# A change to a kernel

A Trainium2 kernel in raw Bass. Each change is traced through the code before it is run; then its result is given, and at the end why.

## The inputs

The reference program's inputs, by name, type and shape:

~~~text
L0_attn_a_x: float32 [4, 1024, 128]
L0_attn_a_Wq: float32 [128, 128]
L0_attn_a_Wk: float32 [128, 128]
L0_attn_a_Wv: float32 [128, 128]
L0_attn_a_Wo: float32 [128, 128]
L0_attn_b_Wq: float32 [128, 128]
L0_attn_b_bq: float32 [128]
L0_attn_b_Wk: float32 [128, 128]
L0_attn_b_bk: float32 [128]
L0_attn_b_Wv: float32 [128, 128]
L0_attn_b_bv: float32 [128]
L0_attn_b_Wa: float32 [16, 128]
L0_attn_b_ba: float32 [16]
L0_attn_b_Wb: float32 [16, 128]
L0_attn_b_bb: float32 [16]
L0_attn_b_conv_q: float32 [128, 1, 4]
L0_attn_b_conv_k: float32 [128, 1, 4]
L0_attn_b_conv_v: float32 [128, 1, 4]
L0_attn_b_Wo: float32 [128, 128]
L0_attn_b_bo: float32 [128]
L0_ffn_gate_w: float32 [128, 8]
L0_ffn_w1: float32 [8, 128, 256]
L0_ffn_w2: float32 [8, 256, 128]
L0_ffn_w3: float32 [8, 128, 256]
~~~

## The kernel

This version passes the check below. Parts that the changes do not touch are left out, as marked.

~~~python
from contextlib import ExitStack
import concourse.bass as bass
from concourse import mybir
F32 = mybir.dt.float32
BF16 = mybir.dt.bfloat16
ALU = mybir.AluOpType
ACT = mybir.ActivationFunctionType
AX = mybir.AxisListType
P = 128
H = 16
D = P // H
B = 4
S = 1024
N = B * S
NT = N // P
# ... lines 16 to 28 left out
E, F = 8, 256
# ... lines 30 to 34 left out
    def done(self, ins):
        ins.then_inc(self.sem, 1)
        self.n = self.n + 1
        self.eng.wait_ge(self.sem, self.n)
# ... lines 39 to 78 left out
def load_and_turn_weights(nc, g, ins):
    with ExitStack() as ctx:
# ... lines 81 to 96 left out
        s_chain = m.sem("chain")
# ... lines 98 to 120 left out
        def _(pool):
# ... lines 122 to 127 left out
            pool.affine_select(out=g.ident[:, :], in_=g.ident[:, :], compare_op=ALU.not_equal, fill=1.0,
                               base=0, pattern=[[-1, P]], channel_multiplier=1).then_inc(s_id, 1)
            for d in range(D):
                for i, w in enumerate([D / (D - 1), 1.0 / (D - 1)]):
                    v = g.varsel[:, i, 32 * i:32 * i + H]
                    pool.wait_ge(s_sel, 2 * d + i)
                    pool.affine_select(out=v, in_=v, compare_op=ALU.not_equal, fill=w, base=-H * d,
                                       pattern=[[-1, H]], channel_multiplier=1).then_inc(s_sel, 1)
# ... lines 136 to 144 left out
        def _(dve):
# ... lines 146 to 157 left out
            chain.done(dve.tensor_tensor(g.wT[:, 0:2, :].rearrange("p w (d h) -> p w h d", h=H), qk,
                                         headmean[:, :, :].unsqueeze(3).to_broadcast([P, 2, H, D]), ALU.subtract))
# ... lines 160 to 176 left out
        s_chain = m.sem("chain")
# ... lines 178 to 377 left out
def attend(nc, g, scr):
    with ExitStack() as ctx:
# ... lines 380 to 592 left out
        def _(dve):
# ... lines 594 to 600 left out
            def normalise(b, s, half):
# ... lines 602 to 607 left out
                dve.tensor_tensor(out, comb[half][:, :, :, 0:D],
                                  rsum[:, half, :, :].unsqueeze(3).to_broadcast([P, CT, GH, D]),
# ... lines 610 to 727 left out
PAIRS = E * (E - 1) // 2
ROW0 = [i * (E - 1) - i * (i - 1) // 2 for i in range(E)]
NPASS = 2 * NT + PAIRS - 1
COL_W, COL_ID, COL_ZERO, ROW = P, P + E, P + 12, 144
# ... lines 732 to 737 left out
def two_loads(nc, where, engine):
    _, values = nc.values_load_multi_w_load_instructions(
        where, engines=[engine], min_val=0, max_val=max(NT * ROW, E * WE),
        skip_runtime_bounds_check_because="the plan is made of counts that the shapes bound")
    return values
def bounded(nc, value, low, high):
    return nc.s_assert_within(value, low, high,
                              skip_runtime_bounds_check_because="the plan is made of counts that the shapes bound")
def part_of(tile):
    return max(i for i in range(len(PARTS)) if PARTS[i] <= tile)
def moe(nc, g, ins, scr, phase, layer, norm_next, out=None):
    with ExitStack() as ctx:
        m = Mem(nc, ctx, phase)
        wall = g.w_all[:, :, :].rearrange("p e f -> p (e f)")
        xr = m.sb("xr", [P, NT, ROW])
# ... lines 753 to 774 left out
        both = m.sb("both", [P, NT, E])
        carry = m.sb("carry", [P, PAIRS, NT + 1])
        member = m.sb("member", [P, PAIRS, NT + 1])
        place = m.sb("place", [P, PAIRS, NT + 1])
        picked = m.sb("picked", [P, PAIRS, NT])
        chosen = m.sb("chosen", [P, PAIRS])
        ends = m.sb("ends", [P, PAIRS])
        base = m.sb("base", [P, PAIRS])
        slot_f = m.sb("slot_f", [P, NT])
        lead = m.sb("lead", [P, NT])
        gap = m.sb("gap", [P, 2, NT])
        tanh = m.sb("tanh", [P, 2, NT])
        weight = m.sb("weight", [P, 2, NT])
        part = m.sb("part", [P, 2, NT, E])
        upper = m.sb("upper", [P, PAIRS])
        lower = m.sb("lower", [P, PAIRS])
        meets = m.sb("meets", [P, PAIRS])
        hits = m.sb("hits", [P, E, PAIRS])
        needed = m.sb("needed", [P, E])
        local = m.sb("local", [P, E])
        prefix = m.sb("prefix", [P, 1])
        upto = m.sb("upto", [P, E])
        turn_of = m.sb("turn_of", [P, E, P], BF16)
        w_f = m.sb("w_f", [1, NPASS])
        c_f = m.sb("c_f", [1, NPASS])
        row_at = m.sb("row_at", [1, NPASS], mybir.dt.int32)
        w_at = m.sb("w_at", [1, NPASS], mybir.dt.int32)
        pe_at = m.sb("pe_at", [1, NPASS, 2], mybir.dt.int32)
        dve_at = m.sb("dve_at", [1, NPASS, 2], mybir.dt.int32)
        slot = m.sb("slot", [P, NT], mybir.dt.uint32)
        ids = m.sb("ids", [P, NT, 2], mybir.dt.uint32)
        xs = m.sb("xs", [P, NT, ROW])
        xs_flat = xs[:, :, :].rearrange("p t o -> p (t o)")
        xgT = m.sb("xgT", [P, NT * P])
        wbuf = m.sb("wbuf", [P, 3, 2 * F])
        gate = m.sb("gate", [P, 3, F])
        hT = m.sb("hT", [P, 3, MF * P])
        y = m.sb("y", [P, NT * P])
        ps_p = m.ps("ps_p", [P, CH])
        ps_g = m.ps("ps_g", [P, CH])
        ps_up = [m.ps(f"ps_up{i}", [P, 2 * F]) for i in range(3)]
        ps_y = [m.ps(f"ps_y{i}", [P, CH]) for i in range(2)]
        s_kept = m.sem("x_kept")
        s_eps = m.sem("eps")
        s_var = m.sem("var")
        s_std = m.sem("std")
        s_nmr = m.sem("scales")
        s_xn = m.sem("xn")
        s_tables = m.sem("tables")
        s_incid = m.sem("incidence")
        s_earlier = m.sem("earlier")
        s_carry = m.sem("carry")
        s_clear = m.sem("cleared")
        s_chain = m.sem("route_chain")
        s_chosen = m.sem("chosen")
        s_pos = m.sem("positions")
        s_count = m.sem("tile_counts")
        s_prefix = m.sem("tile_prefix")
        s_turns = m.sem("pass_turns")
        s_passes = m.sem("passes")
        s_plan = m.sem("plan")
        s_gap = m.sem("gap")
        s_tanh = m.sem("tanh")
        s_weight = m.sem("weights_in_rows")
        s_ids = m.sem("ids_set")
        s_slot = m.sem("slots")
        s_scat, s_back = g.s_scat, g.s_back
        s_load = m.sems("tiles_loaded", len(PARTS) - 1)
        s_rid = m.sem("row_ids_loaded")
        s_gturn = m.sem("rows_turned")
        s_gT = m.sem("rowsT")
        s_wb = m.sem("weights_copied")
        s_up = m.sem("up")
        s_silu = m.sem("silu")
        s_h = m.sem("h")
        s_y = m.sem("y")
        s_sum = m.sem("y_summed")
        s_home = m.sems("x_back", NT // BACK)
        block = m.block()
        before, total = ps_p[:, 0:PAIRS], ps_p[:, PAIRS:2 * PAIRS]
# ... lines 855 to 861 stand in the diff
        def pairs_of(i):
            return slice(ROW0[i], ROW0[i] + E - 1 - i)
        @block.sync
        def _(sp):
            sp.dma_start(resid_tiles, g.x[:, :, :]).then_inc(s_kept, 16)
            sp.wait_ge(s_scat, landed)
            for i, (at, end) in enumerate(zip(PARTS, PARTS[1:])):
                sp.dma_start(xs[:, at:end, :], scr.xg[at * P:end * P, :].rearrange("(t p) o -> p t o", p=P)
                             ).then_inc(s_load[i], 16)
                if i == 4:
                    sp.dma_start(ids[:, :, :], scr.xg.bitcast(mybir.dt.uint32)[:, COL_ID:COL_ID + 2].rearrange(
                        "(t p) o -> p t o", p=P)).then_inc(s_rid, 16)
            sp.wait_ge(s_back, landed)
            if norm_next:
                for i in range(NT // BACK):
                    some = slice(i * BACK, (i + 1) * BACK)
                    sp.dma_start(g.x[:, some, :], resid_tiles[:, some, :]).then_inc(s_home[i], 16)
        @block.gpsimd
        def _(pool):
            def count_up(t, **kw):
                return pool.iota(t, base=kw.get("base", 0), pattern=kw.get("pattern", [[0, 1]]),
                                 channel_multiplier=kw.get("lanes", 0), allow_small_or_imprecise_dtypes=True)
            count_up(rank[:, :], base=E, pattern=[[-1, E]]).then_inc(s_tables, 1)
            pool.memset(unit[:, :], 1.0).then_inc(s_tables, 1)
            pool.memset(earlier[:, :], 1.0).then_inc(s_earlier, 1)
# ... lines 887 to 894 stand in the diff
            pool.memset(carry[:, :, 0:1], 0.0).then_inc(s_carry, 1)
            count_up(tile_from[:, :], lanes=P).then_inc(s_tables, 1)
            count_up(tile_to[:, :], base=P, lanes=P).then_inc(s_tables, 1)
            pool.memset(incid[:, :, :], 0.0).then_inc(s_incid, 1)
            pool.wait_ge(s_incid, 1)
            for i in range(E - 1):
                pool.memset(incid[:, i, pairs_of(i)], 1.0).then_inc(s_incid, 1)
                for j, e in enumerate(range(E)[partners(i)]):
                    pool.memset(incid[:, e, ROW0[i] + j:ROW0[i] + j + 1], 1.0).then_inc(s_incid, 1)
            count_up(order[:, :], base=1, pattern=[[1, P]]).then_inc(s_tables, 1)
            count_up(exp_f[:, :], base=COL_W - COL_ZERO, pattern=[[1, E]]).then_inc(s_tables, 1)
            count_up(tile_back[:, :], base=-(NT - 1) * P, lanes=P).then_inc(s_tables, 1)
            pool.wait_ge(s_tables, 7)
            pool.tensor_copy(tile_b[:, :], tile_back[:, :]).then_inc(s_tables, 1)
            pool.tensor_copy(exp_b[:, :], exp_f[:, :]).then_inc(s_tables, 1)
            pool.memset(y[:, :], 0.0).then_inc(s_clear, 1)
            pool.wait_ge(s_ids, 2)
            pool.wait_ge(s_xn, NPIECE)
            pool.wait_ge(s_weight, 1)
            pool.wait_ge(s_slot, 1)
            for t in range(NT):
                pool.indirect_dma_start(scr.xg, bass.IndirectOffsetOnAxis(slot[:, t:t + 1], 0), xr[:, t, :],
                                        None).then_inc(s_scat, 16)
            pool.wait_ge(s_kept, 16)
            pool.wait_ge(s_rid, 16)
            for t in range(NT):
                pool.wait_ge(s_sum, min(2 * t + PAIRS + 1, NPASS))
                pool.indirect_dma_start(resid, bass.IndirectOffsetOnAxis(ids[:, t, 0:1], 0), y[:, t * P:(t + 1) * P],
                                        None, compute_op=ALU.add).then_inc(s_back, 16)
        @block.tensor
        def _(pe):
            pe.wait_ge(s_earlier, 2)
            pe.wait_ge(s_chosen, 1)
            pe.matmul(before, earlier[:, :], chosen[:, :], start=True, stop=True)
            pe.matmul(total, g.ones[:, :], chosen[:, :], start=True, stop=True).then_inc(s_pos, 1)
            pe.wait_ge(s_count, 1)
            pe.matmul(ps_prefix, earlier[:, :], local[:, E - 1:E], start=True, stop=True).then_inc(s_prefix, 1)
            pe.wait_ge(s_turns, 1)
            pe.wait_ge(s_tables, 9)
            for e in range(E):
                pe.matmul(ps_row, tile_b[:, :], turn_of[:, e, :], start=(e == 0), stop=(e == E - 1))
            for e in range(E):
                mm = pe.matmul(ps_exp, exp_b[:, e:e + 1], turn_of[:, e, :], start=(e == 0), stop=(e == E - 1))
            mm.then_inc(s_passes, 1)
            def turn_rows(j):
                pe.wait_ge(s_load[part_of(j)], 16)
                wait_used(pe, s_gT, j)
                pe.transpose(ps_g[:, j % 4 * P:(j % 4 + 1) * P], xs[:, j, 0:P], g.ident[:, :]).then_inc(s_gturn, 1)
            def up(n, row):
                pe.wait_ge(s_gT, min(n // 2 + 1, NT))
                pe.wait_ge(s_wb, n + 1)
                wait_used(pe, s_h, n - 2)
                for i in range(2 * MF):
                    mm = pe.matmul(ps_up[n % 3][:, i * P:(i + 1) * P], wbuf[:, n % 3, i * P:(i + 1) * P],
                                   xgT[:, bass.ds(row, P)], start=True, stop=True)
                mm.then_inc(s_up, 1)
            def down(n, at0):
                pe.wait_ge(s_h, n + 1)
                wait_used(pe, s_sum, n - 1)
                for i in range(MF):
                    mm = pe.matmul(ps_y[n % 2][:, 0:P], hT[:, n % 3, i * P:(i + 1) * P],
                                   wall[:, bass.ds(at0 + (2 * F + i * P), P)], start=(i == 0), stop=(i == MF - 1))
                mm.then_inc(s_y, 1)
            pe.wait_ge(g.s_experts, 16 * 3 * E)
            pe.wait_ge(s_plan, 1)
            def addresses(n):
                at = two_loads(nc, pe_at[0:1, n, :], nc.tensor.engine)
                return bounded(nc, at[0], 0, (NT - 1) * P), bounded(nc, at[1], 0, (E - 1) * WE)
            row, start = addresses(0)
            starts = {0: start}
            turn_rows(0)
            turn_rows(1)
            for n in range(NPASS):
                up(n, row)
                if n + 1 < NPASS:
                    row, starts[n + 1] = addresses(n + 1)
                if n >= 2:
                    down(n - 2, starts.pop(n - 2))
                if n % 2 == 0 and n // 2 + 2 < NT:
                    turn_rows(n // 2 + 2)
# ... lines 975 to 977 left out
        def _(act):
# ... lines 979 to 982 left out
            for q in range(NPIECE):
                for tile in range(q * PIECE, (q + 1) * PIECE):
                    op = act.activation(xr[:, tile, 0:P], g.x[:, tile, :], ACT.Identity,
                                        bias=g.nmr[:, tile:tile + 1], scale=g.rstd[:, tile:tile + 1])
                op.then_inc(s_xn, 1)
                if q == 2:
                    act.wait_ge(s_gap, 1)
                    act.activation(tanh[:, :, :], gap[:, :, :], ACT.Tanh, scale=0.5).then_inc(s_tanh, 1)
            def copy_weights(n, at0):
                act.activation(wbuf[:, n % 3, :], wall[:, bass.ds(at0, 2 * F)], ACT.Copy).then_inc(s_wb, 1)
            def start_of(n):
                return act.value_load(w_at[0:1, n:n + 1], min_val=0, max_val=(E - 1) * WE)
            def silu(n):
                act.wait_ge(s_up, n + 1)
                wait_used(act, s_h, n - 2)
                act.activation(gate[:, n % 3, :], ps_up[n % 3][:, 0:F], ACT.Silu).then_inc(s_silu, 1)
            act.wait_ge(g.s_experts, 16 * 3 * E)
            act.wait_ge(s_plan, 1)
            for n in range(3):
                copy_weights(n, start_of(n))
            for n in range(NPASS):
                if n + 3 < NPASS:
                    at0 = start_of(n + 3)
                silu(n)
                if n + 3 < NPASS:
                    copy_weights(n + 3, at0)
        @block.vector
        def _(dve):
            chain = Count(dve, s_chain)
            def also(op):
                op.then_inc(s_chain, 1)
                chain.n = chain.n + 1
            def spreads():
                stats = g.stats
                dve.memset(eps[:, :], LN_EPS).then_inc(s_eps, 1)
                also(dve.tensor_tensor(msum[:, :], stats[:, :, 1], stats[:, :, 4], ALU.add))
                chain.done(dve.tensor_tensor(mdiff[:, :], stats[:, :, 1], stats[:, :, 4], ALU.subtract))
                also(dve.tensor_tensor(m2[:, :], stats[:, :, 2], stats[:, :, 5], ALU.add))
                chain.done(dve.scalar_tensor_tensor(out=var[:, :], in0=mdiff[:, :], scalar=0.25 * P,
                                                    in1=mdiff[:, :], op0=ALU.mult, op1=ALU.mult))
                dve.tensor_tensor(var[:, :], var[:, :], m2[:, :], ALU.add).then_inc(s_var, 1)
            def scales():
                dve.wait_ge(s_std, 1)
                chain.done(dve.reciprocal(g.rstd[:, :], std[:, :]))
                dve.scalar_tensor_tensor(out=g.nmr[:, :], in0=msum[:, :], scalar=-0.5, in1=g.rstd[:, :],
                                         op0=ALU.mult, op1=ALU.mult).then_inc(s_nmr, 1)
            def find_best():
                wide = lambda a: a.unsqueeze(2).to_broadcast([P, NT, E])
                ranks = rank[:, :].unsqueeze(1).to_broadcast([P, NT, E])
                for i, src in enumerate((g.raw[:, :, :], left[:, :, :])):
                    top, idx, is_top = best[:, i, :], index[:, i, :], hot[:, i, :, :]
                    chain.done(dve.tensor_reduce(top, src, AX.X, ALU.max))
                    chain.done(dve.tensor_tensor(at[:, :, :], src, wide(top), ALU.is_equal))
                    if i == 0:
                        dve.wait_ge(s_tables, 1)
                    chain.done(dve.tensor_tensor(at[:, :, :], at[:, :, :], ranks, ALU.mult))
                    chain.done(dve.tensor_reduce(idx, at[:, :, :], AX.X, ALU.max))
                    chain.done(dve.tensor_tensor(is_top, wide(idx), ranks, ALU.is_equal))
                    if i == 0:
                        chain.done(dve.scalar_tensor_tensor(out=left[:, :, :], in0=is_top, scalar=-3e38,
                                                            in1=src, op0=ALU.mult, op1=ALU.add))
                        scales()
                chain.done(dve.tensor_tensor(lead[:, :], best[:, 0, :], best[:, 1, :], ALU.subtract))
                dve.tensor_tensor(gap[:, 0, :], lead[:, :], g.rstd[:, :], ALU.mult)
                dve.scalar_tensor_tensor(out=gap[:, 1, :], in0=lead[:, :], scalar=-1.0, in1=g.rstd[:, :],
                                         op0=ALU.mult, op1=ALU.mult).then_inc(s_gap, 1)
                chain.done(dve.tensor_tensor(both[:, :, :], hot[:, 0, :, :], hot[:, 1, :, :], ALU.add))
            def count_pairs():
                for i in range(E - 1):
                    n = E - 1 - i
                    also(dve.tensor_tensor(member[:, pairs_of(i), 1:NT + 1],
                                           both[:, :, i:i + 1].rearrange("p t o -> p o t").to_broadcast([P, n, NT]),
                                           both[:, :, partners(i)].rearrange("p t e -> p e t"), ALU.mult))
                dve.wait_ge(s_chain, chain.n)
                dve.tensor_reduce(chosen[:, :], member[:, :, 1:NT + 1], AX.X, ALU.add).then_inc(s_chosen, 1)
            def weigh():
                dve.wait_ge(s_tanh, 1)
                chain.done(dve.tensor_scalar(weight[:, :, :], tanh[:, :, :], 0.5, 0.5, ALU.mult, ALU.add))
                chain.done(dve.tensor_tensor(part[:, :, :, :], hot[:, :, :, :],
                                             weight[:, :, :].unsqueeze(3).to_broadcast([P, 2, NT, E]), ALU.mult))
                dve.tensor_tensor(xr[:, :, COL_W:COL_W + E], part[:, 0, :, :], part[:, 1, :, :],
                                  ALU.add).then_inc(s_weight, 1)
            def pair_totals():
                dve.wait_ge(s_pos, 1)
                dve.wait_ge(s_tables, 2)
                chain.done(dve.tensor_tensor_scan(ends[:, :], unit[:, 0:PAIRS], total, 0.0, ALU.mult, ALU.add))
                chain.done(dve.tensor_tensor(base[:, :], ends[:, :], total, ALU.subtract))
                also(dve.tensor_tensor(member[:, :, 0:1], base[:, :].unsqueeze(2), before.unsqueeze(2), ALU.add))
            def experts_of_tiles():
                dve.wait_ge(s_tables, 4)
                also(dve.tensor_scalar(upper[:, :], ends[:, :], tile_to[:, 0:1], None, ALU.min))
                chain.done(dve.tensor_scalar(lower[:, :], base[:, :], tile_from[:, 0:1], None, ALU.max))
                chain.done(dve.tensor_tensor(meets[:, :], upper[:, :], lower[:, :], ALU.is_gt))
                dve.wait_ge(s_incid, 1 + E - 1 + PAIRS)
                chain.done(dve.tensor_tensor(hits[:, :, :], incid[:, :, :],
                                             meets[:, :].unsqueeze(1).to_broadcast([P, E, PAIRS]), ALU.mult))
                chain.done(dve.tensor_reduce(needed[:, :], hits[:, :, :], AX.X, ALU.max))
                dve.tensor_tensor_scan(local[:, :], unit[:, 0:E], needed[:, :], 0.0, ALU.mult,
                                       ALU.add).then_inc(s_count, 1)
            def places():
                dve.wait_ge(s_carry, 2)
                chain.done(dve.tensor_tensor_scan(place[:, :, :].rearrange("p k t -> p (k t)"),
                                                  carry[:, :, :].rearrange("p k t -> p (k t)"),
                                                  member[:, :, :].rearrange("p k t -> p (k t)"), 0.0,
                                                  ALU.mult, ALU.add))
                chain.done(dve.tensor_tensor(picked[:, :, :], member[:, :, 1:NT + 1], place[:, :, 1:NT + 1], ALU.mult))
                chain.done(dve.tensor_reduce(slot_f[:, :], picked[:, :, :].rearrange("p k t -> p t k"), AX.X, ALU.add))
                dve.tensor_scalar(slot[:, :], slot_f[:, :], -1.0, None, ALU.add).then_inc(s_slot, 1)
            def order_passes():
                dve.wait_ge(s_prefix, 1)
                chain.done(dve.tensor_copy(prefix[:, :], ps_prefix))
                dve.wait_ge(s_count, 1)
                chain.done(dve.scalar_tensor_tensor(out=upto[:, :], in0=local[:, :], scalar=prefix[:, 0:1],
                                                    in1=needed[:, :], op0=ALU.add, op1=ALU.mult))
                dve.wait_ge(s_tables, 5)
                dve.tensor_tensor(turn_of[:, :, :], order[:, :].unsqueeze(1).to_broadcast([P, E, P]),
                                  upto[:, :].unsqueeze(2).to_broadcast([P, E, P]), ALU.is_equal).then_inc(s_turns, 1)
            def read_plan():
                dve.wait_ge(s_passes, 1)
                also(dve.tensor_scalar(row_at[:, :], ps_row[:, 0:NPASS], float((NT - 1) * P), None, ALU.add))
                chain.done(dve.tensor_scalar(w_f[:, :], ps_exp[:, 0:NPASS], float(E - 1 - (COL_ZERO - COL_W)), float(WE),
                                             ALU.min, ALU.mult))
                also(dve.scalar_tensor_tensor(out=c_f[:, :], in0=row_at[:, :], scalar=ROW / P,
                                              in1=ps_exp[:, 0:NPASS], op0=ALU.mult, op1=ALU.add))
                also(dve.tensor_copy(pe_at[:, :, 0], row_at[:, :]))
                also(dve.tensor_copy(dve_at[:, :, 0], row_at[:, :]))
                chain.done(dve.tensor_scalar(w_at[:, :], w_f[:, :], float((COL_ZERO - COL_W) * WE), None, ALU.add))
                also(dve.tensor_copy(pe_at[:, :, 1], w_at[:, :]))
                chain.done(dve.tensor_scalar(dve_at[:, :, 1], c_f[:, :], float(COL_ZERO), None, ALU.add))
                dve.tensor_copy(w_f[:, :], w_at[:, :]).then_inc(s_plan, 1)
            spreads()
            find_best()
# ... lines 1115 to 1122 stand in the diff
            def take_rows(j):
                dve.wait_ge(s_gturn, j + 1)
                dve.tensor_copy(xgT[:, j * P:(j + 1) * P], ps_g[:, j % 4 * P:(j % 4 + 1) * P]).then_inc(s_gT, 1)
            def product(n):
                dve.wait_ge(s_silu, n + 1)
                wait_used(dve, s_y, n - 2)
                dve.tensor_tensor(hT[:, n % 3, :], gate[:, n % 3, :], ps_up[n % 3][:, F:2 * F],
                                  ALU.mult).then_inc(s_h, 1)
            def add(n):
                at = two_loads(nc, dve_at[0:1, n, :], nc.vector.engine)
                row, col = bounded(nc, at[0], 0, (NT - 1) * P), bounded(nc, at[1], COL_W, (NT - 1) * ROW + COL_ZERO)
                dve.wait_ge(s_y, n + 1)
                wait_used(dve, s_sum, n)
                tile = y[:, bass.ds(row, P)]
                dve.scalar_tensor_tensor(out=tile, in0=ps_y[n % 2][:, 0:P], scalar=xs_flat[:, bass.ds(col, 1)],
                                         in1=tile, op0=ALU.mult, op1=ALU.add).then_inc(s_sum, 1)
            dve.wait_ge(s_clear, 1)
            take_rows(0)
            take_rows(1)
            for n in range(NPASS):
                product(n)
                if n % 2 == 0 and n // 2 + 2 < NT:
                    take_rows(n // 2 + 2)
                if n >= 2:
                    add(n - 2)
            for n in (NPASS - 2, NPASS - 1):
                add(n)
            if norm_next:
                for i in range(NT // BACK):
                    dve.wait_ge(s_home[i], 16)
                    for t in range(i * BACK, (i + 1) * BACK):
                        bn_stats_of(nc, g, t)
def moe_layer(nc, g, ins, scr, phase, layer, norm_next, out=None):
    moe(nc, g, ins, scr, phase + "_moe", layer, norm_next, out)
K = 4
LEFT = K // 2
def project_conv(nc, g, scr, sumsq):
    with ExitStack() as ctx:
        m = Mem(nc, ctx, "conv")
        HB = S // CH
        UNITS = 3 * HB
        xn = m.sb("xn", [P, HB, CT, P])
        xnT = m.sb("xnT", [P, HB, CH])
        ab = m.sb("ab", [48, HB, CH])
        u = m.sb("u", [P, 3, LEFT + S + K - 1 - LEFT])
        y = m.sb("y", [P, 3, S])
        z = m.sb("z", [P, 3, S])
        sq = m.sb("sq", [P, 2, S])
        ps_x = [m.ps(f"ps_x{i}", [P, CH]) for i in range(HB)]
        ps = [m.ps(f"ps{i}", [P, CH]) for i in range(3)]
        ps_g = [m.ps(f"ps_g{i}", [48, CH]) for i in range(HB)]
        ps_s = m.ps("ps_s", [P, 2, TB])
        s_pad = m.sem("padded")
        s_xn = m.sems("xn", HB)
        s_turn = m.sems("turned", HB)
        s_xnT = m.sem("xnT")
        s_mm = m.sem("projected")
        s_got = m.sem("u")
        s_gmm = m.sem("gates")
        s_ab = m.sem("ab")
        s_about = m.sem("ab_stored")
        s_tap = m.sem("tap")
        s_y = m.sems("y", 3)
        s_z = m.sems("z", 3)
        s_sq = m.sems("squared", 2)
        s_sum = m.sem("summed")
        s_ss = m.sem("sums_out")
        s_out = m.sems("stored", 3)
        block = m.block()
        def batches(eng, body):
            body(0, False)
            with eng.Fori(1, B - 1) as b:
                body(b, False)
            body(B - 1, True)
        @block.gpsimd
        def _(pool):
            pool.memset(u[:, :, 0:LEFT], 0.0).then_inc(s_pad, 1)
            pool.wait_ge(s_pad, 1)
            pool.memset(u[:, :, LEFT + S:], 0.0).then_inc(s_pad, 1)
        @block.tensor
# ... lines 1203 to 1341 left out
def solve_and_scan(nc, g, scr, sumsq, q_scale, q, k_chan, a_chan):
    with ExitStack() as ctx:
# ... lines 1344 to 1378 left out
        s_chain = m.sem("chain")
# ... lines 1380 to 1399 left out
        def _(sp):
# ... lines 1401 to 1409 left out
            sp.dma_start(a_chan[:, :], scr.ab[0].unsqueeze(1).to_broadcast([H, D, N])).then_inc(s_chan, 16)
# ... lines 1411 to 1472 left out
        def _(dve):
# ... lines 1474 to 1486 left out
            every = lambda a, n: a.unsqueeze(1).to_broadcast([P, n, TH])
# ... lines 1488 to 1521 left out
            for i in range(L - 1):
# ... lines 1523 to 1525 left out
                chain.done(dve.tensor_tensor(prod, M[:, i, :, i + 1:].unsqueeze(3).to_broadcast(after),
# ... lines 1527 to 1536 left out
            for i in range(L - 1):
# ... lines 1538 to 1540 left out
                chain.done(dve.tensor_tensor(prod, M[:, i, :, i + 1:].unsqueeze(1).to_broadcast(after),
# ... lines 1542 to 1546 left out
            def body(i):
                halves = [slice(r * R // 2, (r + 1) * R // 2) for r in range(2)]
                for p in range(2):
                    dve.wait_ge(s_win[p], 16 * LOADS * (i + 1))
                    for c in range(WB):
# ... lines 1552 to 1555 left out
                        for r, rows in enumerate(halves):
                            wait_used(dve, s_step[r], STEP * n)
                            dve.tensor_tensor(p1[:, c % 2, rows, :, 0:D],
                                              St[:, rows, :].unsqueeze(2).to_broadcast([P, R // 2, L, D]),
                                              xw_t.unsqueeze(1).to_broadcast([P, R // 2, L, D]), ALU.mult
# ... lines 1561 to 1566 left out
                        for r, rows in enumerate(halves):
                            dve.wait_ge(s_step[r], STEP * n + 2)
                            dve.tensor_tensor(p2[:, rows, :, 0:L],
                                              xv[:, p, rows, tok].unsqueeze(2).to_broadcast([P, R // 2, D, L]),
                                              kd_t.unsqueeze(1).to_broadcast([P, R // 2, D, L]), ALU.mult
# ... lines 1572 to 1579 left out
        def _(act):
# ... lines 1581 to 1600 left out
            for th, b, lane in lanes:
                act.dma_start(k_scale[lane, :], scr.k_scale.rearrange("(b x t) -> x b t", b=B, x=2)[th, b]
                              .unsqueeze(0).to_broadcast([H, TH])).then_inc(s_ks, 16)
# ... lines 1604 to 1612 left out
def delta_out(nc, g, scr, q_scale, q, k, a):
    with ExitStack() as ctx:
# ... lines 1615 to 1635 left out
        s_S = m.sem("S")
# ... lines 1637 to 1653 left out
        def _(pool):
            pool.memset(same[:, :, :], 1.0).then_inc(s_same, 1)
            pool.wait_ge(s_same, 1)
            pool.affine_select(out=same[:, :, :], in_=same[:, :, :], compare_op=ALU.is_ge, fill=0.0, base=0,
                               pattern=[[-D, H], [0, D]], channel_multiplier=1).then_inc(s_same, 1)
            pool.wait_ge(s_same, 2)
            pool.affine_select(out=same[:, :, :], in_=same[:, :, :], compare_op=ALU.is_ge, fill=0.0, base=D - 1,
                               pattern=[[D, H], [0, D]], channel_multiplier=-1).then_inc(s_same, 1)
# ... lines 1662 to 1728 left out
        def _(dve):
# ... lines 1730 to 1732 left out
            dve.tensor_tensor(g.x[:, :, :], g.x[:, :, :], bo[:, :].unsqueeze(1).to_broadcast([P, NT, P]), ALU.add)
# ... lines 1734 to 1880 left out
~~~

## The check

Each version is built for the chip and then run in the instruction-level simulator with its race detector on. The run must end, and the outputs must be finite and agree with the reference within bounds. A version can fail by a data race, a semaphore race, a deadlock, NaN or inf, wrong values, a read of memory that it has not written, or a refusal by the build. The simulator fills memory that was never written with NaN and refuses most reads of bytes that still belong to an earlier tile.

## Change 1, to the kernel above

~~~diff
--- before.py
+++ after.py
@@ -855,7 +855,8 @@
         ps_prefix = ps_p[:, 2 * PAIRS:2 * PAIRS + 1]
         ps_row, ps_exp = ps_p[0:1, P:2 * P], ps_p[0:1, 2 * P:3 * P]
         resid = scr.xd if out is None else out.rearrange("b s c -> (b s) c")
-        resid_tiles = resid.rearrange("(t p) c -> p t c", p=P)
+        resid_tiles = resid.rearrange("(p t) c -> p t c" if out is None else "(t p) c -> p t c", p=P)
+        per_tile, per_lane = (1, NT) if out is None else (P, 1)
         landed = 16 * NT * (layer + 1)
         def partners(i):
             return slice(i + 1, E) if i % 2 == 0 else slice(E - 1, i, -1)
@@ -887,8 +888,8 @@
             pool.wait_ge(s_earlier, 1)
             pool.affine_select(out=earlier[:, :], in_=earlier[:, :], compare_op=ALU.is_gt, fill=0.0,
                                base=0, pattern=[[1, P]], channel_multiplier=-1).then_inc(s_earlier, 1)
-            pool.iota(xr[:, :, COL_ID:COL_ID + 1].bitcast(mybir.dt.int32), pattern=[[P, NT], [0, 1]], base=0,
-                      channel_multiplier=1).then_inc(s_ids, 1)
+            pool.iota(xr[:, :, COL_ID:COL_ID + 1].bitcast(mybir.dt.int32), pattern=[[per_tile, NT], [0, 1]],
+                      base=0, channel_multiplier=per_lane).then_inc(s_ids, 1)
             pool.memset(xr[:, :, COL_ID + 1:ROW], 0.0).then_inc(s_ids, 1)
             pool.memset(carry[:, :, :], 1.0).then_inc(s_carry, 1)
             pool.wait_ge(s_carry, 1)
@@ -1115,8 +1116,8 @@
             count_pairs()
             weigh()
             pair_totals()
+            places()
             experts_of_tiles()
-            places()
             order_passes()
             read_plan()
             dve.wait_ge(s_plan, 1)
~~~

### Trace

1. The diff, hunk by hunk.
 - Hunk 1: `resid_tiles` becomes "(p t) c -> p t c" when `out is None` (tensor `scr.xd`), and stays "(t p) c" otherwise. New names `per_tile, per_lane` are (1, NT) or (P, 1).
 - Hunk 2: the iota into column COL_ID of `xr` takes step `per_tile` over NT and channel multiplier `per_lane`.
 - Hunk 3: `places()` moves ahead of `experts_of_tiles()` on the vector queue. Touched: `carry`, `member`, `place`, `picked`, `slot_f`, `slot`; semaphores `s_carry`, `s_chain`, `s_slot`.

2. Row numbering. NT = 4096/128 = 32. With `out is None`, the view "(p t) c" puts token (p, t) at row p*32 + t. The iota gives 0 + 1*t + 32*p. Trips: p=0,t=0 gives 0; p=5,t=7 gives 167; p=127,t=31 gives 4064+31 = 4095. The view gives the same three rows. With `out` set, the view gives t*128+p and the iota 128*t + p, as before. The store, the scatter-add destination `resid` indexed by `ids[:, t, 0:1]`, and the load back all go through the same map.

3. Does anything else read `scr.xd` in the old order? In `moe`, the accesses are `sp.dma_start(resid_tiles, g.x)`, the accumulate into `resid`, and `sp.dma_start(g.x[:, some, :], resid_tiles[:, some, :])`. The store and load back are symmetric, so `g.x` keeps its meaning: partition p, tile t. If `norm_next` is false while `out is None`, a reader elsewhere could matter; the call sites are left out. The name `out` suggests that the last layer writes the output and the others return through `scr.xd`. No printed line reads xd otherwise.

4. Is the id used for anything beyond `resid`? `ids` is loaded from `scr.xg` columns COL_ID:COL_ID+2 and used in the scatter only. The slot comes from `slot_f`, independent of the id. Values up to 4095 stay below 4096 rows, as before. Indices are unique, since p*32+t is a bijection.

5. DMA shapes: `g.x` is [128, 32, 128], and "(p t) c -> p t c" with p=128 gives 128 x 32 x 128, each partition a contiguous 4096 elements, 16 KiB in fp32. The slowest dim is 128 on each side. The load back takes `resid_tiles[:, some, :]`, legal strides. Ordering: the accumulate waits `s_kept` 16 and the load waits `s_back` at `landed`; both cover all rows, so a different row map opens no gap.

6. Iota legality: pattern `[[1, 32],[0, 1]]`, multiplier 32, into a [128,32,1] int32 view. Counts are unchanged, only steps differ; the target is SBUF on GpSimd. `s_ids` still reaches 2 before the scatter.

7. `places()` inputs. It waits `s_carry` 2. The scan reads `carry` and all of `member`. `member[:, :, 1:]` was written in `count_pairs`, closed by `dve.wait_ge(s_chain, chain.n)`. `member[:, :, 0:1]` is written in `pair_totals` by `also(...)`, the last line there: increment without a wait. Formerly `experts_of_tiles` ran between, whose first `chain.done` waited for the count including it. Now what follows `also` directly is `dve.wait_ge(s_carry, 2)` then the scan. Does s_carry carry this write? Its increments come from the pool memsets of `carry`; no.

8. Does `done` wait before issuing? Its body: `ins.then_inc(self.sem, 1)`, then `self.eng.wait_ge(self.sem, self.n)`. The instruction is issued already when `done` is called, so the wait falls after the scan. The previous wait, after `base`, precedes the `also` op. Say chain.n is k after `base`; the `also` makes k+1, the scan k+2, with the wait for k+2 only after it.

9. Can queue order close it? The Trainium skill says the DVE drain does not make a same-engine read-after-write safe, with stale tails measured when no semaphore stands between two ops. The scan reads `member` flat, its first element being `member[:, 0, 0]`, just written. The 28 column-zero elements start each pair's segment, so the slots depend on them. The race detector sees a write and a read of the same bytes with no semaphore between.

10. The other side of the move: `experts_of_tiles` after `places` reads `ends`, `base`, `tile_to`, closed by earlier `done` waits and s_tables 4. Its `upper`/`lower` pair is unaffected. `order_passes` waits s_prefix and s_count, which PE and DVE produce in order. `slot` comes earlier, so the pool scatter starts earlier; it waits `s_xn`, `s_weight`, `s_ids` as before. Pool fills the incidence and tables before the scatter, so no cycle arises.

11. Weighing: the row map closes on both branches. The moved `places()` leaves the write of `member[:, :, 0:1]` and the scan's read adjacent with no wait, on every schedule. The forecast is a data race on `member`, reported before any value comparison.

Verdict before the run: it fails with a data race (chance of passing: 4 in 100).

### Result

The version failed with a data race.

~~~text
RaceCondition: Single-core race (core 0)
READ(moe1_moe_member) without proper synchronization with prior op WRITE(moe1_moe_member) which is DVE instruction #790, but this READ is only synchronized with DVE instructions through #789.
Prior Instruction I-22819 : DVE TensorTensor wait:S[moe1_moe_route_chain]>=29 out=[dt.float32@moe1_moe_member_set:[[924, 128], [33, 28]]] in=[dt.float32@moe1_moe_base_set:[[28, 128], [1, 28]], dt.float32@moe1_moe_ps_p_set:[[512, 128], [1, 28]]] op=AluOpType.add  update:S[moe1_moe_route_chain]++1
Current Instruction I-22821 : DVE TensorScalarPtr wait:S[moe1_moe_carry]>=2 out=[dt.float32@moe1_moe_place_set:[[924, 128], [1, 924]]] in=[dt.float32@moe1_moe_carry_set:[[924, 128], [1, 924]], 0, dt.float32@moe1_moe_member_set:[[924, 128], [1, 924]]] op0=AluOpType.mult reverse0=False op1=AluOpType.add reverse1=False apply_transpose=False is_tensor_scalar_addr=False is_scalar_tensor_tensor=True is_tensor_tensor_scan=True negate_second_output=False  update:S[moe1_moe_route_chain]++1
~~~

## Trying a fix

Steps 7 to 9 found this fault. Instruction #790 (I-22819), whose own wait is for 29, writes 28 column-zero elements of `member`. The scan I-22821 waits only for `carry` 2, so it is covered through #789. The producer in `pair_totals` needs `chain.done`, whatever reader follows.

~~~diff
--- before.py
+++ after.py
@@ -1069,5 +1069,5 @@
                 chain.done(dve.tensor_tensor_scan(ends[:, :], unit[:, 0:PAIRS], total, 0.0, ALU.mult, ALU.add))
                 chain.done(dve.tensor_tensor(base[:, :], ends[:, :], total, ALU.subtract))
-                also(dve.tensor_tensor(member[:, :, 0:1], base[:, :].unsqueeze(2), before.unsqueeze(2), ALU.add))
+                chain.done(dve.tensor_tensor(member[:, :, 0:1], base[:, :].unsqueeze(2), before.unsqueeze(2), ALU.add))
             def experts_of_tiles():
                 dve.wait_ge(s_tables, 4)
~~~

The vector queue now waits for the column-zero write before the scan of `member` is issued. The increment count of `s_chain` is unchanged, and the awaited increment comes from an instruction already issued, so no cycle appears. The later reads of `ends`, `base` and `place` keep their waits. The remaining risk is the new row map: a left-out reader of `scr.xd` in the old order would give wrong values, but the printed store, scatter and load agree. Chance of passing: 92 in 100.

The patched version passed the check.

The run confirms that a wait on `s_chain` after the column-zero write removes the race, and the new row map and the moved `places()` pass together; neither was tested alone, and the patched version was not run on a chip. The patch cures the fault and gives up no part of the change, nor any overlap that the scan could use. "The producer in `pair_totals` needs `chain.done`" is too strong: `dve.wait_ge(s_chain, chain.n)` at the head of `places()` would order the same pair.

## Why change 1 failed

The deciding rule is on the Trainium skill's VectorE page: the drain does not make a same-engine read-after-write safe. The page measured stale reads on trn2 between consecutive ops, so a chip could read stale column-zero values; this pair on a chip is not run. Before the change, the `chain.done` waits in `experts_of_tiles()` protected these lines, because they covered the earlier `also` increment before `places()` began.

The trace in hindsight. Steps 7 to 9 decided it, and they hold. Recounted: 127*32 + 31 = 4095 and 5*32 + 7 = 167, and PAIRS = 8*7/2 = 28 gives the column-zero elements of step 9. The patched version keeps the new row map, the iota and the moved `places()` and passes, which agrees with steps 2, 4, 5, 6 and 10 in the simulator. Step 3 rested partly on left-out call sites and on a reading of the name `out`; the pass shows no wrong value came of it. Step 10's "the pool scatter starts earlier" is more than was shown: `s_slot` is only one of the waits before the scatter, so the scatter may start earlier, and the check does not time it.

To carry over. When a block of vector instructions is moved ahead of another, check whether the block it jumped over held the only wait that covered an earlier increment-only write which the moved block reads.
